# Batch-normalised LoRA attention, top-two expert routing, expert FFN and gated combine

A Trainium2 kernel in raw Bass, and a series of changes to it. Each change is traced through the code, then its result is given.

Pool, PE, ScalarE, Vector and SP each run their own program, and semaphores that count completed instructions and DMAs order them. `run_steps` unrolls each pipeline into front steps, a `Fori` body and back steps. Attention works batch by batch on the rows held in `x_all`; the routed rows are scattered into `queue`, loaded tile by tile, passed through their expert's two matmuls and stored in `yrows`. Pool then gathers each batch's two expert rows per token into one of four `gy` slots, and Vector's `combine_half` adds them, scaled by `gates`, into `x_all` and computes normalisation moments one batch behind. `Progress` counts on `s_dve` the Vector instructions passed to `op`, so that `pg.settle()` orders one Vector instruction after another.

## The inputs

The reference program's inputs, by name, type and shape:

~~~text
L0_attn_x: float32 [32, 256, 128]
L0_attn_W_attn: float32 [384, 128]
L0_attn_W_proj: float32 [128, 128]
L0_attn_lora_attn_A: float32 [128, 64]
L0_attn_lora_attn_B: float32 [64, 384]
L0_attn_lora_proj_A: float32 [128, 64]
L0_attn_lora_proj_B: float32 [64, 128]
L0_attn_bn_gamma: float32 [384]
L0_attn_bn_beta: float32 [384]
L0_ffn_router_ln_scale: float32 [128]
L0_ffn_router_ln_bias: float32 [128]
L0_ffn_router_w: float32 [8, 128]
L0_ffn_router_b: float32 [8]
L0_ffn_expert_ln_scale: float32 [8, 128]
L0_ffn_expert_ln_bias: float32 [8, 128]
L0_ffn_w1: float32 [8, 512, 128]
L0_ffn_b1: float32 [8, 512]
L0_ffn_w2: float32 [8, 128, 512]
L0_ffn_b2: float32 [8, 128]
~~~

## The kernel

This version passes the check below. Parts that the changes do not touch are left out, as marked.

~~~python
from contextlib import ExitStack
import concourse.bass as bass
from concourse import mybir
F32 = mybir.dt.float32
BF16 = mybir.dt.bfloat16
F16 = mybir.dt.float16
I32 = mybir.dt.int32
U32 = mybir.dt.uint32
ALU = mybir.AluOpType
ACT = mybir.ActivationFunctionType
AXX = mybir.AxisListType.X
P = 128
MASKED = -1e30
EPS_BN = 1e-5
EPS_POST = 1e-5
EPS_FFN = 1e-6
RSQRT_GUESS = float(0x5F3759DF)
RSQRT_OPS = 14
class Progress:
    def __init__(self, eng, sem):
        self.eng, self.sem, self.base, self.n = eng, sem, 0, 0
    def did(self, ins):
        ins.then_inc(self.sem, 1)
        self.n += 1
    def settle(self):
        self.eng.wait_ge(self.sem, self.base + self.n)
def wait(eng, sem, value):
    if isinstance(value, int) and value <= 0:
        return
    eng.wait_ge(sem, value)
def run_steps(eng, step, total, unroll, front, back, progress=None, per_step=0):
    loops = (total - front - back) // unroll
    for k in range(front):
        step(k, k % unroll, k // unroll, k)
    if loops:
        start = progress.n if progress else 0
        with eng.Fori(0, loops) as i:
            if progress:
                progress.base = eng.snap(i * (unroll * per_step))
            for j in range(front, front + unroll):
                step(eng.snap(i * unroll + j), j % unroll, eng.snap(i + j // unroll), None)
            if progress:
                assert progress.n - start == unroll * per_step, (progress.n - start, unroll * per_step)
        if progress:
            progress.base, progress.n = 0, start + loops * unroll * per_step
    for k in range(front + loops * unroll, total):
        step(k, k % unroll, k // unroll, k)
def build(nc, x, w_attn, w_proj, la_a, la_b, lp_a, lp_b, gamma, beta, r_ls, r_lb, r_w, r_b,
          e_ls, e_lb, w1, b1, w2, b2, out):
    NB, T, C = x.shape
    E, H, _ = w1.shape
    R = la_a.shape[1]
    HC = H // P
    NTOK = NB * T
    NT = NTOK // P
    TPB = T // P
    CAP = NTOK + P
    DUMMY = E * CAP
    NB0 = 22
    NG = 2 * E
    NTILE = 2 * NT + NG
    NTILE0 = 2 * NB0 * TPB + E
    assert NTILE % 4 == 0 and NTILE <= 2 * P and NTILE - NTILE0 >= 2 * NB0
    assert C == P and TPB == 2
    queue = nc.dram_tensor("queue", [DUMMY + NG * P, P], F32, kind="Internal").ap()
    yrows = nc.dram_tensor("yrows", [NTILE * P, P], F32, kind="Internal").ap()
    with ExitStack() as ctx:
        def sb(name, shape, dt=F32):
            return ctx.enter_context(nc.sbuf_tensor(name, shape, dt))
        def sem(name):
            return ctx.enter_context(nc.semaphore(name))
        bank = [ctx.enter_context(nc.psum_tensor(f"bank{i}", [P, 512], F32)) for i in range(8)]
        xT = sb("xT", [P, NTOK])
        x_all = sb("x_all", [P, NT, P])
        w1T = sb("w1T", [P, E, H])
        w2T = sb("w2T", [P, E, HC, P])
        b2_bc = sb("b2_bc", [P, E, P])
# ... lines 78 to 82 left out
        def late(shape):
            n, at = 1, late_used[0]
            for d in shape[1:]:
                n *= d
            late_used[0] += n
            assert late_used[0] <= NTOK
            names = "abcd"[:len(shape) - 1]
            return xT[:, at:at + n].rearrange(f"p ({' '.join(names)}) -> p {' '.join(names)}",
                                              **dict(zip(names, shape[1:])))
# ... lines 92 to 103 left out
        one_col = sb("one_col", [P, 1])
        s_const, s_par, s_go = sem("s_const"), sem("s_par"), sem("s_go")
        s_pe, s_dve, s_act, s_pool = sem("s_pe"), sem("s_dve"), sem("s_act"), sem("s_pool")
        CH, RING = 4, 4
        NCH = NT // CH
        xin = sb("xin", [P, RING, CH, 132])
        s_xin = [sem(f"s_xin{i}") for i in range(RING)]
        s_t1, s_cp1 = sem("s_t1"), sem("s_cp1")
        s_ev = [sem("s_ev_act"), sem("s_ev_dve")]
        x_chunks = x.rearrange("b t c -> (b t) c").rearrange("(n j p) c -> n p j c", j=CH, p=P)
        wa = sb("wa", [P, 3, P])
# ... lines 115 to 134 left out
        MT = sb("MT", [P, P])
# ... lines 136 to 142 left out
        RW = sb("RW", [P, E])
# ... lines 144 to 148 left out
        el_d = sb("el_d", [P, E])
        s_w = [sem("s_w0"), sem("s_w1")]
        s_w1t, s_w2t, s_w1c, s_w2c, s_lbc, s_w1f, s_w1o = [sem(n) for n in (
            "s_w1t", "s_w2t", "s_w1c", "s_w2c", "s_lbc", "s_w1f", "s_w1o")]
        U = 4
# ... lines 154 to 172 left out
        (s_xts, s_z, s_v, s_zs, s_vs, s_sc, s_mx, s_p, s_pt, s_pts, s_y, s_xh, s_xht, s_xhts,
         s_lg, s_oh, s_rk, s_pos, s_vv, s_ln, s_rr, s_yr, s_lr) = [sem(n) for n in (
            "s_xts", "s_z", "s_v", "s_zs", "s_vs", "s_sc", "s_mx", "s_p", "s_pt", "s_pts", "s_y", "s_xh",
            "s_xht", "s_xhts", "s_lg", "s_oh", "s_rk", "s_pos", "s_vv", "s_ln", "s_rr", "s_yr", "s_lr")]
        s_scat = [sem(f"s_scat{i}") for i in range(U)]
        n0_h = sb("n0_h", [P, E], F16)
        n_all = sb("n_all", [P, E])
        n_g = sb("n_g", [P, 2, E])
        base_g = sb("base_g", [P, 2, E])
        tiles_i, tiles_s = sb("tiles_i", [P, NG], I32), sb("tiles_s", [P, NG], I32)
        tiles, incl, tb0 = sb("tiles", [P, NG]), sb("incl", [P, NG]), sb("tb0", [P, NG])
        look = sb("look", [P, 2, NG + 1])
        g_iota = sb("g_iota", [P, NG + 1])
        j_iota = sb("j_iota", [P, 2])
        cmp = sb("cmp", [P, 2, NG])
        part_j = sb("part_j", [P, 2])
        pick = sb("pick", [P, 2, NG + 1])
        picked = sb("picked", [P, 2, 2, NG + 1])
        tab_p = sb("tab_p", [P, 2, 2])
        tab = sb("tab", [1, 2, NTILE], I32)
        tab_row, tab_e = tab[:, 0, :], tab[:, 1, :]
        ends_i = sb("ends_i", [1, E], I32)
        ohs = late([P, NT * 2, E])
        yf = sb("yf", [P, NT * 2])
        gd = sb("gd", [P, NT])
        gsum = sb("gsum", [P, NT])
        s_n0, s_tot, s_tabp, s_tabt, s_tab, s_pad, s_padd, s_zero, s_gd, s_ge = [sem(n) for n in (
            "s_n0", "s_tot", "s_tabp", "s_tabt", "s_tab", "s_pad", "s_padd", "s_zero", "s_gd", "s_ge")]
        s_ypos = sem("s_ypos")
        XR = 4
        xg = late([P, XR, P])
        xgT = late([P, 2, P])
        w1c = late([P, 2, H])
        hs = late([P, 2, HC, P])
        ysb = late([P, XR, P])
        s_xg = [sem(f"s_xg{i}") for i in range(XR)]
        s_yo = [sem(f"s_yo{i}") for i in range(XR)]
        s_gt, s_gts, s_w1s, s_h, s_hs, s_yy, s_ys = [sem(n) for n in (
            "s_gt", "s_gts", "s_w1s", "s_h", "s_hs", "s_yy", "s_ys")]
        gy = late([P, U, TPB, 2, P])
        yidx = sb("yidx", [P, U, TPB, 2], I32)
        st7, mv7 = sb("st7", [P, TPB, 6]), sb("mv7", [P, TPB, 2])
        neg_mv = sb("neg_mv", [P, NT, 2])
        eps_col = sb("eps_col", [P, 1])
        ln7, r7 = sb("ln7", [P, 2, TPB]), sb("r7", [P, 2, TPB])
        sh7 = sb("sh7", [P, 2, TPB])
        s_yi, s_comb, s_mv, s_ln7, s_r7, s_sh7, s_os, s_out = [sem(n) for n in (
            "s_yi", "s_comb", "s_mv", "s_ln7", "s_r7", "s_sh7", "s_os", "s_out")]
        s_gy = [sem(f"s_gy{i}") for i in range(U)]
        N_PARAM = 14
        s_own_dve, s_own_pool = sem("s_own_dve"), sem("s_own_pool")
        def own_wait(eng, s_own):
            eng.sem_inc(s_own, 1)
        out_v = out.rearrange("b (j p) c -> b p j c", p=P)
        s_x1 = sem("s_x1")
        zero_col = sb("zero_col", [P, 1])
        def x_row(b, t):
            return x_all[:, bass.ds(b * TPB + t, 1), :].rearrange("p a c -> p (a c)")
        block = ctx.enter_context(nc.Block())
        @block.sync
        def _(sp):
            def load_chunk(c, slot):
                sp.dma_start(xin[:, slot, :, 0:P], x_chunks[c]).then_inc(s_xin[slot], 16)
            for c in range(RING):
                load_chunk(c, c)
            with nc.allow_non_contiguous_dma(reason="small parameters, transposed"):
                for dst, src in ((wa[:], w_attn.rearrange("(i a) c -> i a c", a=3)), (wp[:], w_proj),
                                 (aA[:], la_a), (aB[:], la_b), (pA[:], lp_a), (pB[:], lp_b),
                                 (gb[:, 0, :], gamma.rearrange("(a p) -> p a", p=P)),
                                 (gb[:, 1, :], beta.rearrange("(a p) -> p a", p=P)),
                                 (rls[:], r_ls.unsqueeze(1)), (rlb[:], r_lb.unsqueeze(1)),
                                 (rb[:], r_b.unsqueeze(0)), (rwT[:], r_w.rearrange("e d -> d e")),
                                 (els[:], e_ls.rearrange("e d -> d e")), (elb[:], e_lb.rearrange("e d -> d e"))):
                    sp.dma_start(dst, src).then_inc(s_par, 16)
            sp.dma_start(b2_bc[:], b2.partition_broadcast(P)).then_inc(s_go, 16)
            with sp.Fori(1, NCH // RING) as i:
                for j in range(RING):
                    sp.wait_ge(s_t1, i * RING + (j - RING + 1))
                    sp.wait_ge(s_cp1, i * RING + (j - RING + 1))
                    load_chunk(i * RING + j, j)
            wait(sp, s_const, 1)
            sp.dma_start(queue[DUMMY:DUMMY + NG * P, :].rearrange("(a p) c -> p a c", p=P),
                         zeros[:, :].unsqueeze(1).to_broadcast([P, NG, P])).then_inc(s_zero, 16)
            def load_expert(e, slot):
                wait(sp, s_w2t, e - 1)
                wait(sp, s_w1f, e - 1)
                sp.dma_start(w1n[:, slot], w1[e].rearrange("(k p) d -> p k d", p=P)).then_inc(s_w[slot], 16)
                sp.dma_start(w2n[:, slot], w2[e]).then_inc(s_w[slot], 16)
                sp.dma_start(b1r[:, slot], b1[e].unsqueeze(0)).then_inc(s_w[slot], 16)
            for e in range(2):
                load_expert(e, e)
            with sp.Fori(1, E // 2) as i:
                for j in range(2):
                    load_expert(sp.snap(i * 2 + j), j)
            sp.wait_ge(s_pad, 1)
            for e in range(E):
                end = sp.value_load(ends_i[0:1, e:e + 1], min_val=e * CAP, max_val=e * CAP + NTOK)
                sp.dma_start(queue[bass.ds(end, P), :], zeros[:]).then_inc(s_padd, 16)
            for q in range(U):
# ... lines 272 to 275 left out
            def load_rows(j, slot):
                wait(sp, s_gt, j - XR + 1)
                row = sp.value_load(tab_row[0:1, bass.ds(j, 1)], min_val=0, max_val=DUMMY + (NG - 1) * P)
                sp.dma_start(xg[:, slot], queue[bass.ds(row, P), :]).then_inc(s_xg[slot], 16)
            def ffn_step(k, slot, use, known):
                if known is None or known < NTILE:
                    load_rows(k, slot)
                if known is None or known >= 4:
                    j = k - 4
                    wait(sp, s_ys, j + 1)
                    sp.dma_start(yrows[bass.ds(j * P, P), :], ysb[:, slot]).then_inc(s_yo[slot], 16)
            run_steps(sp, ffn_step, NTILE + 4, XR, 4, 4)
            with sp.Fori(0, NB) as b:
                sp.wait_ge(s_os, b + 1)
# ... lines 290 to 292 left out
        def _(pool):
# ... lines 294 to 313 left out
            pg.did(pool.iota(j_iota[:], [[P, 2]], base=0, channel_multiplier=1, allow_small_or_imprecise_dtypes=True))
            pg.did(pool.iota(base_g[:, 0, :], [[CAP, E]], base=0, channel_multiplier=0, allow_small_or_imprecise_dtypes=True))
            pg.did(pool.iota(ebase[:], [[CAP, E]], base=0, channel_multiplier=0, allow_small_or_imprecise_dtypes=True))
            pg.settle()
            pg.did(pool.affine_select(out=ident[:], in_=ones[:], pattern=[[-1, P]], compare_op=ALU.is_equal,
                                      fill=0.0, base=0, channel_multiplier=1))
            pg.did(pool.affine_select(out=ident_b[:], in_=ones_b[:], pattern=[[-1, P]], compare_op=ALU.is_equal,
                                      fill=0.0, base=0, channel_multiplier=1))
            pg.did(pool.affine_select(out=mask_b[:], in_=mask_b[:], pattern=[[-1, P]], compare_op=ALU.is_ge,
                                      fill=MASKED, base=0, channel_multiplier=1))
            pg.did(pool.affine_select(out=before[:], in_=ones_h[:], pattern=[[1, P]], compare_op=ALU.is_gt,
                                      fill=0.0, base=0, channel_multiplier=-1))
            pg.did(pool.affine_select(out=not_before[:], in_=ones_h[:], pattern=[[-1, P]], compare_op=ALU.is_ge,
                                      fill=0.0, base=0, channel_multiplier=1))
            pg.settle()
            pool.sem_inc(s_const, 1)
            with pool.Fori(0, NCH // RING) as i:
                for j in range(RING):
                    pool.wait_ge(s_xin[j], i * 16 + 16)
                    pool.tensor_copy(x_all[:, bass.ds(i * (RING * CH) + j * CH, CH), :],
                                     xin[:, j, :, 0:P]).then_inc(s_cp1, 1)
            def scatter_step(b, q, use, known):
                wait(pool, s_pos, b + 1)
                own_wait(pool, s_own_pool)
                for t in range(TPB):
                    for c in range(2):
                        pool.indirect_dma_start(
                            out=queue, out_offset=bass.IndirectOffsetOnAxis(pos_i[:, q, t, c:c + 1], 0),
                            in_=xh[:, q, t, :], in_offset=None).then_inc(s_scat[q], 16)
            run_steps(pool, scatter_step, NB, U, 0, 0)
            def gather_step(b, r, n_tiles):
                wait(pool, s_comb, b - U + 1)
                pool.tensor_copy(yidx[:, r], ypos[:, bass.ds(b * TPB, TPB), :]).then_inc(s_yi, 1)
                wait(pool, s_yi, b + 1)
                own_wait(pool, s_own_pool)
                for t in range(TPB):
                    for c in range(2):
                        pool.indirect_dma_start(
                            out=gy[:, r, t, c, :], out_offset=None, in_=yrows[0:n_tiles * P, :],
                            in_offset=bass.IndirectOffsetOnAxis(yidx[:, r, t, c:c + 1], 0)).then_inc(s_gy[r], 16)
            for first, last, n_tiles in ((0, NB0, NTILE0), (NB0, NB, NTILE)):
                for q in range(XR):
                    pool.wait_ge(s_yo[q], 16 * len(range(q, n_tiles, XR)))
                if first == 0:
                    pool.wait_ge(s_ypos, 1)
                run_steps(pool, lambda n, q, use, known: gather_step(n + first, (q + first) % U, n_tiles),
                          last - first, U, U if first == 0 else 0, 0)
        s_fold_pe, s_fold_dve = sem("s_fold_pe"), sem("s_fold_dve")
        @block.tensor
        def _(pe):
            mm, tr = pe.matmul, pe.transpose
            pe.wait_ge(s_const, 1)
            gram = bank[7][:, 0:P + 1]
            def gram_zero(start):
                return mm(gram, zeros[:], xin[:, 0, 0, 0:P + 1], start=start, stop=not start)
            pe.wait_ge(s_xin[0], 16)
            gram_zero(True)
            def chunk_step(k, q, use, known):
                pe.wait_ge(s_xin[q], use * 16 + 16)
                wait(pe, s_ev[q % 2], use * 2 + q // 2)
                for t in range(CH):
                    tr(bank[q % 2][:, t * P:(t + 1) * P], xin[:, q, t, 0:P], ident[:])
                for t in range(CH):
                    last = mm(gram, xin[:, q, t, 0:P], xin[:, q, t, 0:P + 1], start=False, stop=False)
                last.then_inc(s_t1, 1)
            run_steps(pe, chunk_step, NCH, RING, RING, 0)
            gram_zero(False)
            def round_opens(r):
                wait(pe, s_fold_dve, r)
            pe.wait_ge(s_par, 16 * N_PARAM)
            for h in range(2):
                pe.wait_ge(s_ev[h], NCH // 2)
            tr(bank[0][0:R, 0:P], aA[:], ident[:])
            tr(bank[0][0:R, P:2 * P], pA[:], ident[:]).then_inc(s_fold_pe, 1)
            round_opens(1)
            mm(bank[1][:, 0:3 * P], aAT[:], aB[:], start=True, stop=True)
            mm(bank[2][:, 0:P], wp[:], ident[:], start=True, stop=False)
# ... lines 391 to 412 left out
            def expert_step(e, q, use, known):
# ... lines 414 to 426 left out
                mm(bank[4 + q][:], inv_c[:], b1r[:, q, :], start=False, stop=True).then_inc(s_w1f, 1)
            run_steps(pe, expert_step, E, 2, 2, 0)
            pe.wait_ge(s_w2c, E)
            pe.wait_ge(s_w1o, E)
# ... lines 431 to 433 left out
            def add(t, weights, m, **kw):
                return mm(bank[7][:, t * E:(t + 1) * E], weights[:], m, skip_group_check=True, **kw)
            mm(tally, ones_h[:], base_h[:].rearrange("p t e -> p (t e)"), start=True, stop=False,
               skip_group_check=True)
            def rank_rest(s):
                for t in range(TPB):
                    add(t, not_before, m_sum[:, s, t, :], start=False, stop=False)
                return add(0, ones_h, m_sum[:, s, 1, :], start=False, stop=False)
            def z_and_v(b, s, q):
                pe.wait_ge(s_xts, b + 1)
                wait(pe, s_zs, b)
                mm(bank[0][:, 0:T], MT[:], xTs[:, s, :], start=True, stop=True).then_inc(s_z, 1)
                wait(pe, s_vs, b)
                for t in range(TPB):
                    o = bank[1][:, t * P:(t + 1) * P]
                    mm(o, ones_b[:], cv3[:], start=True, stop=False)
                    last = mm(o, xTs[:, s, t * P:(t + 1) * P], wvvT[:], start=False, stop=True)
                last.then_inc(s_v, 1)
            def scores(b, s):
                pe.wait_ge(s_zs, b + 1)
                wait(pe, s_p, b - 1)
                sc = bank[2 + s]
                mm(sc[:, 0:P], ident_b[:], mask_b[:], start=True, stop=False)
                mm(sc[:, 0:P], zT[:, s, 0:P], xTs[:, s, 0:P], start=False, stop=True)
                mm(sc[:, P:2 * P], zT[:, s, P:T], xTs[:, s, 0:P], start=True, stop=True)
                mm(sc[:, 2 * P:3 * P], ident_b[:], mask_b[:], start=True, stop=False)
                mm(sc[:, 2 * P:3 * P], zT[:, s, P:T], xTs[:, s, P:T], start=False, stop=True).then_inc(s_sc, 1)
            def attend_step(k, q, use, known):
# ... lines 462 to 501 left out
                if has[4]:
# ... lines 503 to 509 left out
                    add(1, before, m_sum[:, s, 1, :], start=False, stop=False).then_inc(s_rk, 1)
            run_steps(pe, attend_step, NB + 4, U, 5, 4)
            pe.wait_ge(s_n0, 1)
            mm(bank[4][:, 0:E], ones_h[:], n0_h[:], start=True, stop=True)
# ... lines 514 to 522 left out
            def ffn_step(k, q, use, known):
                if known is None or known < NTILE:
                    pe.wait_ge(s_xg[q], use * 16 + 16)
                    wait(pe, s_gts, k - 1)
                    tr(bank[q % 2][:, 0:P], xg[:, q, :], ident[:]).then_inc(s_gt, 1)
                if known is None or 0 <= known - 1 < NTILE:
                    j, s = k - 1, (q - 1) % 2
                    pe.wait_ge(s_gts, j + 1)
                    pe.wait_ge(s_w1s, j + 1)
                    wait(pe, s_hs, j - 1)
                    for h in range(HC):
                        last = mm(bank[2 + s][:, h * P:(h + 1) * P], w1c[:, s, h * P:(h + 1) * P], xgT[:, s, :],
                                  start=True, stop=True)
                    last.then_inc(s_h, 1)
                if known is None or 0 <= known - 2 < NTILE:
                    j, s = k - 2, q % 2
                    e = pe.value_load(tab_e[0:1, bass.ds(j, 1)], min_val=0, max_val=E - 1)
                    pe.wait_ge(s_hs, j + 1)
                    wait(pe, s_ys, j - 1)
                    for h in range(HC):
                        last = mm(bank[4 + s][:, 0:P], hs[:, s, h, :],
                                  w2T[:, bass.ds(e, 1), h, :].rearrange("p a d -> p (a d)"),
                                  start=(h == 0), stop=(h == HC - 1))
                    last.then_inc(s_yy, 1)
            run_steps(pe, ffn_step, NTILE + 2, XR, 4, 2)
        @block.scalar
        def _(act):
            def cp(out_, in_, bias=0.0):
                return act.activation(out_, in_, ACT.Identity, bias=bias)
# ... lines 552 to 555 left out
            def expert_step(e, q, use, known):
                act.wait_ge(s_w1t, e + 1)
                wait(act, s_w1o, e - 1)
                cp(w1raw[:, q, :], bank[q][:]).then_inc(s_w1c, 1)
                act.wait_ge(s_w2t, e + 1)
                cp(w2T[:, bass.ds(e, 1), :, :].rearrange("p a h d -> p (a h d)"), bank[2 + q][:]).then_inc(s_w2c, 1)
            run_steps(act, expert_step, E, 2, 2, 0)
            act.preload_act_table_set("natural_log_exp_and_others")
            for h in range(2):
                act.wait_ge(s_ev[h], NCH // 2)
            act.wait_ge(s_fold_dve, 5)
            def copy_xT(b, s):
                wait(act, s_sc, b - 1)
                cp(xTs[:, s, :], xT[:, bass.ds(b * T, T)]).then_inc(s_xts, 1)
            def copy_z_v(b, q):
                act.wait_ge(s_z, b + 1)
                wait(act, s_sc, b - 1)
                cp(zT[:, q % 2, :], bank[0][:, 0:T], bias=u_z[:]).then_inc(s_zs, 1)
                act.wait_ge(s_v, b + 1)
                wait(act, s_y, b - U + 1)
                cp(vs[:, q % U].rearrange("p t c -> p (t c)"), bank[1][:, 0:T]).then_inc(s_vs, 1)
            def attend_step(k, q, use, known):
# ... lines 578 to 605 left out
                if has[3]:
                    for t in range(TPB):
                        last = act.activation(x_row(k - 3, t), x_row(k - 3, t), ACT.Identity, bias=zero_col[:],
                                              scale=rr_all[:, bass.ds(k - 3, 1), 0, t])
                    last.then_inc(s_x1, 1)
                if has[2]:
                    b, s = k - 2, q % 2
# ... lines 613 to 615 left out
                    act.activation(rr_all[:, bass.ds(b, 1), :, :].rearrange("p a n t -> p (a n) t"), lnv[:, s], ACT.Exp,
                                   scale=-0.5).then_inc(s_rr, 1)
            run_steps(act, attend_step, NB + 3, U, 5, 3)
            act.wait_ge(s_gd, 1)
            act.activation(gates[:, :, 1], gd[:], ACT.Exp).then_inc(s_ge, 1)
            def ffn_step(k, q, use, known):
                if known is None or known < NTILE:
                    act.wait_ge(s_gt, k + 1)
                    wait(act, s_h, k - 1)
                    cp(xgT[:, q % 2, :], bank[q % 2][:, 0:P], bias=one_col[:]).then_inc(s_gts, 1)
                if known is None or 0 <= known - 1 < NTILE:
                    j, s = k - 1, (q - 1) % 2
                    act.wait_ge(s_h, j + 1)
                    wait(act, s_yy, j - 1)
                    act.activation(hs[:, s].rearrange("p h t -> p (h t)"), bank[2 + s][:], ACT.Gelu).then_inc(s_hs, 1)
            run_steps(act, ffn_step, NTILE + 1, 2, 4, 1)
            act.preload_act_table_set("natural_log_exp_and_others")
            def norm_step(b, s, use, known):
# ... lines 634 to 644 left out
                for t in range(TPB):
                    last = act.activation(x_row(b, t), x_row(b, t), ACT.Identity, bias=sh7[:, s, t:t + 1],
                                          scale=r7[:, s, t:t + 1])
                last.then_inc(s_os, 1)
            run_steps(act, norm_step, NB, 2, 0, 0)
        @block.vector
        def _(v):
            pg = Progress(v, s_dve)
            def op(ins):
                pg.did(ins)
# ... lines 655 to 677 left out
            pg.settle()
            v.sem_inc(s_fold_dve, 1)
            v.wait_ge(s_fold_pe, 2)
            op(v.tensor_tensor(wm[:].rearrange("p a c -> p (a c)"), bank[1][:, 0:3 * P],
# ... lines 682 to 685 left out
            pg.settle()
            v.sem_inc(s_fold_dve, 1)
            v.wait_ge(s_fold_pe, 3)
            op(v.tensor_copy(wmT[:].rearrange("c (i a) -> c a i", a=3),
# ... lines 690 to 692 left out
            pg.settle()
            v.sem_inc(s_fold_dve, 1)
            v.wait_ge(s_fold_pe, 4)
            pj = bank[1][:, 0:3 * (P + 1)].rearrange("p (g c) -> p g c", g=3)
# ... lines 697 to 722 left out
            pg.settle()
            v.sem_inc(s_fold_dve, 1)
            v.wait_ge(s_fold_pe, 5)
            op(v.tensor_copy(MT[:], bank[2][:, 0:P]))
# ... lines 727 to 732 left out
            for n in range(3):
# ... lines 734 to 738 left out
                pg.settle()
            v.sem_inc(s_fold_dve, 1)
            def expert_step(e, q, use, known):
                wait(v, s_w1f, e - 1)
                v.tensor_scalar(l_bc[:, q, :], ones[:], el_d[:, bass.ds(e, 1)], None, ALU.mult).then_inc(s_lbc, 1)
                v.wait_ge(s_w1f, e + 1)
                v.scalar_tensor_tensor(out=w1T[:, bass.ds(e, 1), :].rearrange("p a h -> p (a h)"),
                                       in0=w1raw[:, q, :], scalar=els[:, bass.ds(e, 1)], in1=bank[4 + q][:],
                                       op0=ALU.mult, op1=ALU.add).then_inc(s_w1o, 1)
            run_steps(v, expert_step, E, 2, 2, 0)
            v.wait_ge(s_cp1, NCH)
            lgb = bank[5][:, T:T + TPB * E].rearrange("p (t e) -> p t e", e=E)
            rkb = bank[7][:, 0:TPB * E].rearrange("p (t e) -> p t e", e=E)
            def attend_step(k, q, use, known):
                has = {d: known is None or 0 <= known - d < NB for d in (0, 1, 2, 3, 4, 5)}
                if known == NB + 1:
                    with nc.allow_low_precision(reason="whole numbers up to 2 * NT"):
                        v.tensor_reduce(n0_h[:], oh_all[:, 0:NB0 * TPB].rearrange("p t k e -> p e (t k)"),
                                        AXX, ALU.add).then_inc(s_n0, 1)
                b2, q2, s2 = k - 2, (q - 2) % U, q % 2
                b4, s4 = k - 4, q % 2
                b5, q5 = k - 5, (q - 5) % U
                def one_hots(b):
                    return oh_all[:, bass.ds(b * TPB, TPB), :, :]
# ... lines 763 to 769 left out
                if has[3]:
                    b, slot = k - 3, (q - 3) % U
                    v.wait_ge(s_rr, b + 1)
                    wait(v, s_scat[slot], (use if q == 3 else use - 1) * (16 * 2 * TPB))
                    for t in range(TPB):
                        last = v.tensor_scalar(xh[:, slot, t, :], x_row(b, t), mv[:, (q - 3) % 2, t, 0:1],
                                               rr_all[:, bass.ds(b, 1), 1, t], ALU.subtract, ALU.mult)
                    last.then_inc(s_xh, 1)
                if has[4]:
                    v.wait_ge(s_lg, b4 + 1)
                if has[2]:
                    v.wait_ge(s_y, b2 + 1)
                    for t in range(TPB):
                        last = v.scalar_tensor_tensor(
                            out=x_row(b2, t), in0=bank[5][:, t * P:(t + 1) * P], scalar=rinv[:, s2, t:t + 1],
                            in1=x_row(b2, t), op0=ALU.mult, op1=ALU.add)
                    last.then_inc(s_yr, 1)
                if has[5]:
# ... lines 788 to 802 left out
                if has[2]:
                    if not has[4]:
                        v.wait_ge(s_yr, b2 + 1)
                    for t in range(TPB):
                        op(v.bn_stats(st6[:, t, :], x_row(b2, t)))
                pg.settle()
                if has[4]:
# ... lines 810 to 825 left out
            PER_STEP = 1 + 2 + 1 + 2 + 2 + 1 + 1 + 2 + 1
            run_steps(v, attend_step, NB + 5, U, 8, 5, progress=pg, per_step=PER_STEP)
            v.sem_inc(s_gd, 1)
            v.wait_ge(s_tot, 1)
            ends, n0 = bank[7][:, 0:E], bank[4][:, 0:E]
# ... lines 831 to 833 left out
            pg.settle()
            v.sem_inc(s_pad, 1)
            op(v.tensor_tensor(n_g[:, 1, :], n_all[:], n_g[:, 0, :], ALU.subtract))
            op(v.tensor_tensor(base_g[:, 1, :], base_g[:, 0, :], n_g[:, 0, :], ALU.add))
# ... lines 838 to 866 left out
            pg.settle()
            v.sem_inc(s_tabp, 1)
            v.wait_ge(s_tabt, 1)
            op(v.tensor_copy(tab[:], bank[4][0:1, :].rearrange("p (n j) -> p n j", n=2)[:, :, 0:NTILE]))
            pg.settle()
            v.sem_inc(s_tab, 1)
            def late_routing(part):
                if part == 0:
                    n0_rows = NB0 * TPB * 2
                    for g, rows in enumerate((slice(0, n0_rows), slice(n0_rows, NT * 2))):
                        n = rows.stop - rows.start
                        op(v.tensor_tensor(ohs[:, rows, :], oh_all[:].rearrange("p t k e -> p (t k) e")[:, rows, :],
                                           look[:, 0, g * E:(g + 1) * E].unsqueeze(1).to_broadcast([P, n, E]),
                                           ALU.mult))
                    v.wait_ge(s_ge, 1)
                    op(v.tensor_scalar(gsum[:], gates[:, :, 1], 1.0, None, ALU.add))
                elif part == 1:
                    op(v.tensor_reduce(yf[:], ohs[:], AXX, ALU.add))
                    op(v.reciprocal(gates[:, :, 0], gsum[:]))
                else:
                    op(v.tensor_tensor(ypos[:].rearrange("p t k -> p (t k)"),
                                       pos_all[:].rearrange("p t k -> p (t k)"), yf[:], ALU.subtract))
                    op(v.tensor_tensor(gates[:, :, 1], gates[:, :, 1], gates[:, :, 0], ALU.mult))
                pg.settle()
            v.wait_ge(s_go, 16)
            def ffn_part(k, q, used, fetch, finish):
                if fetch:
                    e = v.value_load(tab_e[0:1, bass.ds(k, 1)], min_val=0, max_val=E - 1)
                    wait(v, s_h, k - 1)
                    v.tensor_copy(w1c[:, q % 2, :], w1T[:, bass.ds(e, 1), :].rearrange("p a h -> p (a h)")
                                  ).then_inc(s_w1s, 1)
                if finish:
                    j, s, slot = k - 2, q % 2, (q - 2) % XR
                    e = v.value_load(tab_e[0:1, bass.ds(j, 1)], min_val=0, max_val=E - 1)
                    v.wait_ge(s_yy, j + 1)
                    wait(v, s_yo[slot], used * 16)
                    v.tensor_tensor(ysb[:, slot, :], bank[4 + s][:, 0:P],
                                    b2_bc[:, bass.ds(e, 1), :].rearrange("p a c -> p (a c)"), ALU.add
                                    ).then_inc(s_ys, 1)
            def ffn_step(k, q, use, known):
                ffn_part(k, q, use if q >= 2 else use - 1, True, known is None or known >= 2)
                if known in (1, 2, 3):
                    late_routing(known - 1)
                if known == 3:
                    v.sem_inc(s_ypos, 1)
            K0 = NTILE + 2 - 2 * NB0
            run_steps(v, ffn_step, K0, XR, 4 + K0 % XR, 0)
            def combine_half(b, r, use, half, stats=True, moments=True):
                pg.settle()
                if half == 0:
                    if stats:
                        v.sem_inc(s_comb, 1)
                    wait(v, s_gy[r], use * 64 + 64)
                for t in range(TPB):
                    op(v.scalar_tensor_tensor(
                        out=x_row(b, t), in0=gy[:, r, t, half, :], scalar=gates[:, bass.ds(b * TPB + t, 1), half],
                        in1=x_row(b, t), op0=ALU.mult, op1=ALU.add))
                if half == 0 and moments:
                    store_moments(b - 2)
                if stats:
                    moments_half(b - 1, half)
            def moments_half(b, half):
                for t in range(TPB):
                    if half == 0:
                        op(v.bn_stats(st7[:, t, :], x_row(b, t)))
                    else:
                        op(v.bn_aggr(mv7[:, t, :], st7[:, t, :]))
            def store_moments(b):
                v.tensor_scalar(neg_mv[:, bass.ds(b * TPB, TPB), :], mv7[:], -1.0, None, ALU.mult).then_inc(s_mv, 1)
            v.wait_ge(s_x1, NB)
            def both_step(m, q, use, known):
                k, kq = m + K0, (q + K0) % XR
                ffn_part(k, kq, (K0 - 2) // XR + use * (2 * U // XR) + (q + (K0 - 2) % XR) // XR,
                         known is None or known + K0 < NTILE, True)
                combine_half(use * U + q // 2, q // 2, use, q % 2, known is None or known >= 2,
                             known is None or known >= 4)
            BOTH = 2 * NB0
            run_steps(v, both_step, BOTH, 2 * U, 4 + (BOTH - 4 - 2) % (2 * U), 2, progress=pg, per_step=4)
            def tail_step(n, q, use, known):
                b, r = n + NB0, (q + NB0) % U
                b_use = use + NB0 // U + (q + NB0 % U) // U
                for half in range(2):
                    combine_half(b, r, b_use, half)
            NB1 = NB - NB0
            run_steps(v, tail_step, NB1, U, NB1 % U, 0, progress=pg, per_step=8)
            pg.settle()
            store_moments(NB - 2)
            moments_half(NB - 1, 0)
            pg.settle()
            moments_half(NB - 1, 1)
            pg.settle()
            store_moments(NB - 1)
NAMES = ("x", "W_attn", "W_proj", "lora_attn_A", "lora_attn_B", "lora_proj_A", "lora_proj_B", "bn_gamma", "bn_beta")
FFN_NAMES = ("router_ln_scale", "router_ln_bias", "router_w", "router_b", "expert_ln_scale", "expert_ln_bias",
             "w1", "b1", "w2", "b2")
def kernel(**inputs):
    import numpy as np
    import concourse.bacc as bacc
    from concourse.bass_utils import run_bass_kernel_spmd
    nc = bacc.Bacc("TRN2", target_bir_lowering=False, num_devices=1)
    arrays, args = {}, []
    for name in ["L0_attn_" + n for n in NAMES] + ["L0_ffn_" + n for n in FFN_NAMES]:
        a = np.ascontiguousarray(inputs[name])
        arrays[name] = a
        args.append(nc.dram_tensor(name, a.shape, mybir.dt.from_np(a.dtype), kind="ExternalInput").ap())
    shape = inputs["L0_attn_x"].shape
    out = nc.dram_tensor("out", shape, F32, kind="ExternalOutput").ap()
    build(nc, *args, out)
    r = run_bass_kernel_spmd(nc, [arrays], core_ids=[0])
    return r.results[0]["out"]
~~~

## The check

Each version is built for the chip and then run in the instruction-level simulator with its race detector on. The run must end, and the outputs must be finite and agree with the reference within bounds. A version can fail by a data race (a PSUM bank conflict among them), a semaphore race, a deadlock, NaN or inf, wrong values, a read of memory that it has not written, or a refusal by the build. The simulator fills memory that was never written with NaN and refuses most reads of bytes that still belong to an earlier tile.

## Change 1, to the kernel above

~~~diff
--- before.py
+++ after.py
@@ -914,13 +914,15 @@
             def combine_half(b, r, use, half, stats=True, moments=True):
                 pg.settle()
                 if half == 0:
-                    if stats:
-                        v.sem_inc(s_comb, 1)
                     wait(v, s_gy[r], use * 64 + 64)
                 for t in range(TPB):
-                    op(v.scalar_tensor_tensor(
+                    last = v.scalar_tensor_tensor(
                         out=x_row(b, t), in0=gy[:, r, t, half, :], scalar=gates[:, bass.ds(b * TPB + t, 1), half],
-                        in1=x_row(b, t), op0=ALU.mult, op1=ALU.add))
+                        in1=x_row(b, t), op0=ALU.mult, op1=ALU.add)
+                    if half == 0:
+                        op(last)
+                if half == 1:
+                    last.then_inc(s_comb, 1)
                 if half == 0 and moments:
                     store_moments(b - 2)
                 if stats:
@@ -941,14 +943,14 @@
                 combine_half(use * U + q // 2, q // 2, use, q % 2, known is None or known >= 2,
                              known is None or known >= 4)
             BOTH = 2 * NB0
-            run_steps(v, both_step, BOTH, 2 * U, 4 + (BOTH - 4 - 2) % (2 * U), 2, progress=pg, per_step=4)
+            run_steps(v, both_step, BOTH, 2 * U, 4 + (BOTH - 4 - 2) % (2 * U), 2, progress=pg, per_step=3)
             def tail_step(n, q, use, known):
                 b, r = n + NB0, (q + NB0) % U
                 b_use = use + NB0 // U + (q + NB0 % U) // U
                 for half in range(2):
                     combine_half(b, r, b_use, half)
             NB1 = NB - NB0
-            run_steps(v, tail_step, NB1, U, NB1 % U, 0, progress=pg, per_step=8)
+            run_steps(v, tail_step, NB1, U, NB1 % U, 0, progress=pg, per_step=6)
             pg.settle()
             store_moments(NB - 2)
             moments_half(NB - 1, 0)
~~~

The change moves the `s_comb` increment onto the last `half == 1` combine of `combine_half`, takes that half's combines out of the `Progress` count and lowers both `per_step` values. Two things are to be checked: whether `s_comb` reaches `b - U + 1` only after all reads of the `gy` slot being refilled, and whether the `half == 1` writes of `x_row` are complete before `moments_half` reads them.

`gather_step` calls `wait(pool, s_comb, b - U + 1)` with `U = 4`, and `last.then_inc(s_comb, 1)` sits on the second `half == 1` combine of each batch. That half's `pg.settle()` has already waited for the `half == 0` combines, and Vector's queue is strict FIFO. A count of `b - 3` means batches 0 to `b - 4` have read their slots, so the first place holds. The `Fori` body also adds up: 4 * 4 + 4 * 2 = 24 = 8 * 3.

`settle` waits for `self.base + self.n`, which in these front steps only `did` raises. Step 1 (batch 0, `half == 1`, `stats` false) issues two uncounted combines into `x_row(0, t)` and nothing counted. Step 2's `pg.settle()` therefore awaits the same count as step 1's. `stats` is now true, and `moments_half(0, 0)` issues `v.bn_stats(st7[:, t, :], x_row(b, t))`.

Of those combines only the second raises a semaphore, `s_comb`, which batch 1's gather does not await (-2). The Trainium skill's VectorE page denies that DRAIN orders a read after a write, although intervening instructions, present here, spare a chip. The read of `x_all` is unordered.

Verdict: it fails with a data race.

Result: the version failed with a data race.

~~~text
RaceCondition: Single-core race (core 0)
READ(x_all) without proper synchronization with prior op WRITE(x_all) which is DVE instruction #1052, but this READ is only synchronized with DVE instructions through #1050.
Prior Instruction I-4305 : DVE TensorScalarPtr wait:S[s_dve]>=500 out=[dt.float32@x_all_set:[[8192, 128], [1, 128]]] in=[dt.float32@xT_set+4480:[[8192, 128], [1, 128]], dt.float32@gates_set+1:[[128, 128], [2, 1]], dt.float32@x_all_set:[[8192, 128], [1, 128]]] op0=AluOpType.mult reverse0=False op1=AluOpType.add reverse1=False apply_transpose=False is_tensor_scalar_addr=False is_scalar_tensor_tensor=True is_tensor_tensor_scan=False negate_second_output=False 
Current Instruction I-4346 : DVE BNStats out=[dt.float32@st7_set:[[12, 128], [1, 6]]] in=[dt.float32@x_all_set:[[8192, 128], [1, 128]]]  update:S[s_dve]++1
~~~

## Change 2, to the kernel above

~~~diff
--- before.py
+++ after.py
@@ -903,6 +903,14 @@
                     v.tensor_tensor(ysb[:, slot, :], bank[4 + s][:, 0:P],
                                     b2_bc[:, bass.ds(e, 1), :].rearrange("p a c -> p (a c)"), ALU.add
                                     ).then_inc(s_ys, 1)
+            AHEAD = 2
+            def fetch_w1(k, q):
+                e = v.value_load(tab_e[0:1, bass.ds(k, 1)], min_val=0, max_val=E - 1)
+                wait(v, s_h, k - XR + 1)
+                v.tensor_copy(w1c[:, q % XR, :], w1T[:, bass.ds(e, 1), :].rearrange("p a h -> p (a h)")
+                              ).then_inc(s_w1s, 1)
+            for k in range(AHEAD):
+                fetch_w1(k, k)
             def ffn_step(k, q, use, known):
                 ffn_part(k, q, use if q >= 2 else use - 1, True, known is None or known >= 2)
                 if known in (1, 2, 3):
~~~

The change adds `fetch_w1`, called for tiles 0 and 1 before `ffn_step` runs, which copies expert weights into `w1c` and increments `s_w1s`, while `ffn_part` keeps its own fetches. Two things are to be checked: whether `s_w1s` at `j + 1` still means that `w1c` holds tile `j`'s weights, and whether `ffn_part`'s writes of `w1c` stay ordered against the matmuls reading it.

PE's `pe.wait_ge(s_w1s, j + 1)` takes one increment per tile, in tile order. `fetch_w1` adds two, for tiles 0 and 1, and `ffn_part` then starts again at tile 0. For tile 2 the awaited third increment is `ffn_part`'s copy for tile 0, when `w1c[:, 0]` still holds tile 0's weights. The count no longer names the tile. That fault needs the third copy to have been issued, so what this copy does comes first.

`w1c` has two slots. `fetch_w1(0, 0)` writes slot 0 and `fetch_w1(1, 1)` slot 1; their waits on `s_h` are for -3 and -2, and `wait` returns at once for values up to 0. `ffn_step` 0 then calls `ffn_part` with `k = 0`: `wait(v, s_h, k - 1)` is for -1, again no wait, and its `tensor_copy` writes slot 0.

The first write of slot 0 raised only `s_w1s`, which Vector does not await, and neither `pg.settle()` nor another semaphore stands between. Two writes of one slot are unordered. PE's matmuls for tile 0, released by the first increment, are equally unguarded against the rewrite.

Verdict: it fails with a data race.

Result: the version failed with a data race.

~~~text
RaceCondition: Single-core race (core 0)
WRITE(xT) without proper synchronization with prior op WRITE(xT) which is DVE instruction #837, but this WRITE is only synchronized with DVE instructions through #836.
Prior Instruction I-3861 : DVE TensorCopy out=[dt.float32@xT_set+1792:[[8192, 128], [1, 512]]] in=[dt.float32@w1T_set:R[DVE_tmp_3866][[4096, 128], [1, 512]]]  update:S[s_w1s]++1
Current Instruction I-3893 : DVE TensorCopy out=[dt.float32@xT_set+1792:[[8192, 128], [1, 512]]] in=[dt.float32@w1T_set:R[DVE_tmp_3898][[4096, 128], [1, 512]]]  update:S[s_w1s]++1
~~~

## Change 3, to the kernel above

~~~diff
--- before.py
+++ after.py
@@ -349,7 +349,7 @@
                 for t in range(TPB):
                     for c in range(2):
                         pool.indirect_dma_start(
-                            out=gy[:, r, t, c, :], out_offset=None, in_=yrows[0:n_tiles * P, :],
+                            out=gy[:, r, t, c, :], out_offset=None, in_=yrows,
                             in_offset=bass.IndirectOffsetOnAxis(yidx[:, r, t, c:c + 1], 0)).then_inc(s_gy[r], 16)
             for first, last, n_tiles in ((0, NB0, NTILE0), (NB0, NB, NTILE)):
                 for q in range(XR):
~~~

The change gives the indirect gathers in `gather_step` all of `yrows` as their source, in place of its first `n_tiles * P` rows. Two things are to be checked: whether the `yidx` values of the first `NB0` batches name only rows whose stores the `s_yo` waits cover, and whether the first pass's declared source is ordered against every store into `yrows` that may still be in flight.

`gather_step` picks rows by `IndirectOffsetOnAxis(yidx[:, r, t, c:c + 1], 0)`. Both sources begin at row 0 with the same row length, so each offset names the same bytes as before. The first pass's offsets lie inside the old slice, below `NTILE0 * P`: 22 batches fill at most 88 whole tiles, plus one partial tile per expert, which is `2 * NB0 * TPB + E`. Pool first waits on each `s_yo[q]` for 16 per store of tiles `q`, `q + 4`, … below `NTILE0`. Vector's `wait(v, s_yo[slot], used * 16)` keeps one store per semaphore in flight, so those counts mean landed rows.

Stores of tiles `NTILE0` to `NTILE - 2` may be in flight in the first pass, and the `s_yo` waits do not order them against the wider source. They write rows that no first-pass offset names, and a gather reads only named rows. The kernel already relies on this: `scatter_step` issues four scatters with `out=queue` and no wait between them, although the Trainium skill's DMA page leaves such DMAs unordered. In the second pass `n_tiles` is `NTILE`, so slice and whole coincide.

Verdict: it passes the check.

Result: the version passed the check.
